# GNN kernel: edge-ranking prefix split into two early runs, and the GAT row write-out shared between the Scalar engine and GpSimd

A Trainium2 kernel in raw Bass, reviewed for correctness before it was run.

## The reference

~~~python
import numpy as np
import jax
import jax.numpy as jnp
def _softmax(x, axis=-1):
    return jax.nn.softmax(x, axis=axis)
def _gelu(x):
    return jax.nn.gelu(x, approximate=True)
def _silu(x):
    return jax.nn.silu(x)
def _sigmoid(x):
    return jax.nn.sigmoid(x)
def _layernorm(x, axis=-1, eps=1e-05):
    m = jnp.mean(x, axis=axis, keepdims=True)
    v = jnp.var(x, axis=axis, keepdims=True)
    return (x - m) / jnp.sqrt(v + eps)
def _scatter_add(tgt, idx, src, axis=0):
    return tgt.at[idx].add(src)
def _segment_sum(src, seg, n):
    return jax.ops.segment_sum(src, seg, n)
kernel_name = 'mk_gnn_resnorm_d2_gnn_r16_10d177'
def setup_inputs(seed: int=0):
    np.random.seed(seed)
    _w = jnp.asarray
    def _rec_inputs():
        import jax
        import jax.numpy as jnp
        _gk = jax.random.key(seed)
        x = -0.000202 + 1 * jax.random.normal(jax.random.fold_in(_gk, 1), (6250, 128), jnp.float32)
        _s = jax.random.randint(jax.random.fold_in(_gk, 2), (100000,), 0, 6250, jnp.int32)
        _d = jax.random.randint(jax.random.fold_in(_gk, 3), (100000,), 0, 6250, jnp.int32)
        _loop = jnp.arange(6250, dtype=jnp.int32)
        src = jnp.concatenate([_s, _d, _loop])
        dst = jnp.concatenate([_d, _s, _loop])
        _o = jnp.argsort(dst, stable=True)
        src = src[_o]
        dst = dst[_o]
        edge_type_4 = jax.random.randint(jax.random.fold_in(_gk, 12), (206250,), 0, 4, jnp.int32)
        edge_weight = jax.random.uniform(jax.random.fold_in(_gk, 13), (206250,), jnp.float32, 0.0, 0.999999)
        return (x, src, dst, edge_type_4, edge_weight)
    x, src, dst, edge_type_4, edge_weight = _rec_inputs()
    def _L0_gnn_setup():
        import jax, jax.numpy as jnp
        import numpy as np
        N_TYPES = 4
        NEG_SLOPE = 0.01
        def _conv(x, row, col, edge_type, edge_weight, W, b):
            N = x.shape[0]
            deg = jax.ops.segment_sum(jnp.ones(col.shape[0], dtype=x.dtype), col, num_segments=N)
            deg_inv_sqrt = jnp.where(deg > 0, deg ** (-0.5), jnp.zeros((), x.dtype))
            norm = deg_inv_sqrt[row] * deg_inv_sqrt[col] * edge_weight
            xw = jnp.einsum('ni,tio->tno', x, W)
            x_j = xw[edge_type, col] * norm[:, None]
            out = jax.ops.segment_sum(x_j, row, num_segments=N) + b
            return jax.nn.leaky_relu(out, negative_slope=NEG_SLOPE)
        key = jax.random.key(seed)
        ks = jax.random.split(key, 10)
        N, d, E = (3125, 128, 625000)
        x = jax.random.normal(ks[0], (N, d), dtype=jnp.float32)
        edge_index = jax.random.randint(ks[1], (2, E), 0, N, dtype=jnp.int64 if jax.config.jax_enable_x64 else jnp.int32)
        edge_type = jax.random.randint(ks[2], (E,), 0, N_TYPES)
        edge_attr = jax.random.uniform(ks[3], (E,), dtype=jnp.float32)
        bound = float(np.sqrt(6.0 / (d + d)))
        W1 = jax.random.uniform(ks[4], (N_TYPES, d, d), minval=-bound, maxval=bound, dtype=jnp.float32)
        W2 = jax.random.uniform(ks[5], (N_TYPES, d, d), minval=-bound, maxval=bound, dtype=jnp.float32)
        W3 = jax.random.uniform(ks[6], (N_TYPES, d, d), minval=-bound, maxval=bound, dtype=jnp.float32)
        b1 = jnp.zeros((d,), jnp.float32)
        b2 = jnp.zeros((d,), jnp.float32)
        b3 = jnp.zeros((d,), jnp.float32)
        return {'x': x, 'edge_index': edge_index, 'edge_type': edge_type, 'edge_attr': edge_attr, 'W1': W1, 'b1': b1, 'W2': W2, 'b2': b2, 'W3': W3, 'b3': b3}
    _L0_gnn_all = _L0_gnn_setup()
    _L0_gnn_in = {k: v for k, v in _L0_gnn_all.items() if k in ('W1', 'b1', 'W2', 'b2', 'W3', 'b3')}
    del _L0_gnn_all
    def _L1_gnn_setup():
        import jax, jax.numpy as jnp
        import numpy as np
        N_NODES = 3125
        N_EDGES = 100000
        IN_CH = 128
        OUT_CH = 64
        HEADS = 2
        NEG_SLOPE = 0.2
        key = jax.random.key(seed)
        ks = jax.random.split(key, 8)
        x = jax.random.normal(ks[0], (N_NODES, IN_CH), dtype=jnp.float32)
        edge_index = jax.random.randint(ks[1], (2, N_EDGES), 0, N_NODES, dtype=jnp.int64)
        edge_weight = jax.random.uniform(ks[2], (N_EDGES,), dtype=jnp.float32)
        W = jax.random.normal(ks[3], (IN_CH, HEADS * OUT_CH), dtype=jnp.float32) * (1.0 / np.sqrt(IN_CH))
        att_src = jax.random.normal(ks[4], (HEADS, OUT_CH), dtype=jnp.float32) * (1.0 / np.sqrt(OUT_CH))
        att_dst = jax.random.normal(ks[5], (HEADS, OUT_CH), dtype=jnp.float32) * (1.0 / np.sqrt(OUT_CH))
        bias = jnp.zeros((HEADS * OUT_CH,), dtype=jnp.float32)
        return {'x': x, 'edge_index': edge_index, 'edge_weight': edge_weight, 'W': W, 'att_src': att_src, 'att_dst': att_dst, 'bias': bias}
    _L1_gnn_all = _L1_gnn_setup()
    _L1_gnn_in = {k: v for k, v in _L1_gnn_all.items() if k in ('W', 'att_src', 'att_dst', 'bias')}
    del _L1_gnn_all
    return {'x': x, 'src': src, 'dst': dst, 'edge_type_4': edge_type_4, 'edge_weight': edge_weight, 'L0_gnn_W1': _L0_gnn_in['W1'], 'L0_gnn_b1': _L0_gnn_in['b1'], 'L0_gnn_W2': _L0_gnn_in['W2'], 'L0_gnn_b2': _L0_gnn_in['b2'], 'L0_gnn_W3': _L0_gnn_in['W3'], 'L0_gnn_b3': _L0_gnn_in['b3'], 'L1_gnn_W': _L1_gnn_in['W'], 'L1_gnn_att_src': _L1_gnn_in['att_src'], 'L1_gnn_att_dst': _L1_gnn_in['att_dst'], 'L1_gnn_bias': _L1_gnn_in['bias']}
def reference(x, src, dst, edge_type_4, edge_weight, L0_gnn_W1, L0_gnn_b1, L0_gnn_W2, L0_gnn_b2, L0_gnn_W3, L0_gnn_b3, L1_gnn_W, L1_gnn_att_src, L1_gnn_att_dst, L1_gnn_bias):
    import jax
    import jax.numpy as jnp
    def _L0_gnn_ref(x, edge_index, edge_type, edge_attr, W1, b1, W2, b2, W3, b3):
        import jax, jax.numpy as jnp
        import numpy as np
        N_TYPES = 4
        NEG_SLOPE = 0.01
        def _conv(x, row, col, edge_type, edge_weight, W, b):
            N = x.shape[0]
            deg = jax.ops.segment_sum(jnp.ones(col.shape[0], dtype=x.dtype), col, num_segments=N)
            deg_inv_sqrt = jnp.where(deg > 0, deg ** (-0.5), jnp.zeros((), x.dtype))
            norm = deg_inv_sqrt[row] * deg_inv_sqrt[col] * edge_weight
            xw = jnp.einsum('ni,tio->tno', x, W)
            x_j = xw[edge_type, col] * norm[:, None]
            out = jax.ops.segment_sum(x_j, row, num_segments=N) + b
            return jax.nn.leaky_relu(out, negative_slope=NEG_SLOPE)
        row, col = (edge_index[0], edge_index[1])
        z1 = _conv(x, row, col, edge_type, edge_attr, W1, b1)
        z2 = _conv(z1, row, col, edge_type, edge_attr, W2, b2)
        z3 = _conv(z2, row, col, edge_type, edge_attr, W3, b3)
        return (x + z1 + z2 + z3) / 4
    def _L1_gnn_ref(x, edge_index, edge_weight, W, att_src, att_dst, bias):
        import jax, jax.numpy as jnp
        import numpy as np
        N_NODES = 3125
        N_EDGES = 100000
        IN_CH = 128
        OUT_CH = 64
        HEADS = 2
        NEG_SLOPE = 0.2
        x_masked = x * (x != 0.0).astype(x.dtype)
        n = x.shape[0]
        xp = (x_masked @ W).reshape(n, HEADS, OUT_CH)
        loops = jnp.arange(n, dtype=edge_index.dtype)
        src = jnp.concatenate([edge_index[0], loops])
        dst = jnp.concatenate([edge_index[1], loops])
        a_src = jnp.einsum('nhc,hc->nh', xp, att_src)
        a_dst = jnp.einsum('nhc,hc->nh', xp, att_dst)
        alpha = jax.nn.leaky_relu(a_src[src] + a_dst[dst], NEG_SLOPE)
        m = jax.ops.segment_max(alpha, dst, num_segments=n)
        e = jnp.exp(alpha - m[dst])
        s = jax.ops.segment_sum(e, dst, num_segments=n)
        alpha = e / (s[dst] + 1e-16)
        msg = alpha[:, :, None] * xp[src]
        out = jax.ops.segment_sum(msg, dst, num_segments=n)
        return out.reshape(n, HEADS * OUT_CH) + bias
    edge_index = jnp.stack([src, dst])
    x = _layernorm(x + _L0_gnn_ref(x, edge_index, edge_type_4, edge_weight, L0_gnn_W1, L0_gnn_b1, L0_gnn_W2, L0_gnn_b2, L0_gnn_W3, L0_gnn_b3), axis=-1)
    x = _layernorm(x + _L1_gnn_ref(x, edge_index, edge_weight, L1_gnn_W, L1_gnn_att_src, L1_gnn_att_dst, L1_gnn_bias), axis=-1)
    return x
_drawn_inputs = setup_inputs
def setup_inputs(seed=0):
    import zlib
    import numpy as np
    out = dict(_drawn_inputs(seed))
    spreads = {'L0_gnn_b1': (0.0, 0.486),
     'L0_gnn_b2': (0.0, 2.0),
     'L0_gnn_b3': (0.0, 2.0),
     'L1_gnn_bias': (0.0, 0.1)}
    factors = {'edge_weight': 8.0,
     'L0_gnn_W1': 4.376,
     'L0_gnn_W2': 8.0,
     'L0_gnn_W3': 8.0,
     'L1_gnn_att_src': 3.029,
     'L1_gnn_att_dst': 4.972}
    for name, (base, spread) in spreads.items():
        noise = np.random.default_rng([zlib.crc32(name.encode()), seed]).standard_normal(out[name].shape)
        drawn = base * np.exp(spread * noise) if base else spread * noise
        out[name] = jnp.asarray(drawn.astype(out[name].dtype))
    for name, factor in factors.items():
        out[name] = (out[name] * factor).astype(out[name].dtype)
    return out
~~~

## The kernel before

This version passed the check below.

Parts that the change does not touch are left out, as marked.

~~~python
from contextlib import ExitStack
import concourse.bass as bass
from concourse import mybir
F32, BF16 = mybir.dt.float32, mybir.dt.bfloat16
I32, U32, U8 = mybir.dt.int32, mybir.dt.uint32, mybir.dt.uint8
ALU = mybir.AluOpType
ACT = mybir.ActivationFunctionType
AX = mybir.AxisListType
P = 128
N_NODES, D, N_EDGES, N_TYPES, HEADS = 6250, 128, 206250, 4, 2
HC = D // HEADS
NB = -(-N_NODES // P)
FULL, REST = N_NODES // P, N_NODES % P
PAD_NODE = NB * P
NBINS = NB + 1
COLS = -(-N_EDGES // P)
LAST_COLS = N_EDGES - (P - 1) * COLS
SCATTER = 31
EARLY = 4 * (2 * SCATTER)
ACT_BINS = 30
HIST = 13
EDGES_PAD = P * COLS
BIG = 2.0 ** 100
NO_NODE = -1.0
class Plan:
    def __init__(self, tiles, part, ring):
        self.tiles, self.part, self.ring = tiles, part, ring
        per = tiles * P
        most = (N_EDGES + NB * (per - 1)) // per
# ... lines 30 to 34 left out
GCN = Plan(tiles=1, part=10, ring=3)
GAT = Plan(tiles=4, part=1, ring=6)
ROW = HEADS * (HC + 1) + HEADS
GAT_W = ROW + HEADS
C = 7
CHUNKS = [slice(c * C, (c + 1) * C) for c in range(NB // C)]
class Step:
    def __init__(self, plan, base, i=None):
        self.plan, self.base, self.i = plan, base, i
    def live(self, lag):
        return self.i is not None or 0 <= self.base + lag < self.plan.steps
# ... lines 46 to 50 left out
    def landed(self, lag, earlier=0, dmas=1):
        c = 16 * dmas * ((self.base + lag) // self.plan.ring + 1 + earlier)
        return c if self.i is None else self.i * (16 * dmas) + c
def run_steps(eng, plan, behind, ahead, body):
    whole = (plan.steps - ahead - behind) // plan.ring
    start, end = behind, behind + whole * plan.ring
# ... lines 57 to 66 left out
class Chain:
    def __init__(self, eng, sem):
        self.eng, self.sem, self.n = eng, sem, 0
    def __call__(self, ins):
        ins.then_inc(self.sem, 1)
        self.n += 1
        self.eng.wait_ge(self.sem, self.n)
    def loose(self, ins):
        ins.then_inc(self.sem, 1)
        self.n += 1
        self.eng.wait_ge(self.sem, self.n - 1)
def gnn_kernel(nc, x, src, dst, etype, weight, w1, b1, w2, b2, w3, b3, w_gat, att_src, att_dst,
               bias_gat, out):
    ctx = ExitStack()
    with ctx:
        def sb(name, shape, dt=F32, scope=ctx):
            return scope.enter_context(nc.sbuf_tensor(name, shape, dt))
        def sem(name):
            return ctx.enter_context(nc.semaphore(name))
        gcn_slots = nc.dram_tensor("gcn_slots", [P * GCN.slots, 3], F32).ap()
        by_dst = [nc.dram_tensor(f"by_dst_{n}", [EDGES_PAD + GAT.tiles * P, 1], dt).ap()
                  for n, dt in (("src", I32), ("dst", F32))]
        gcn_table = nc.dram_tensor("gcn_table", [NB * P * N_TYPES, D], F32).ap()
        gat_table = nc.dram_tensor("gat_table", [NB * P + 1, ROW], F32).ap()
        iota = sb("iota", [P, P])
        iota_b = sb("iota_b", [P, P], BF16)
        ident = sb("ident", [P, P])
        before = sb("before", [P, P])
        ones = sb("ones", [P, P])
        zeros = sb("zeros", [P, COLS], BF16)
        w_all = sb("w_all", [P, 3, N_TYPES * D])
        w_att = sb("w_att", [P, D])
        w_row = sb("w_row", [P, GAT_W])
        row_one = sb("row_one", [P, GAT_W])
        att_tmp = sb("att_tmp", [P, 2, D])
        bias = sb("bias", [P, 4, D])
        att = sb("att", [P, 2, D])
        inv_deg = sb("inv_deg", [P, NB])
        deg_mask = sb("deg_mask", [P, NB])
        falls_i = sb("falls_i", [1, 1], I32)
        gcn_block = sb("gcn_block", [1, GCN.groups], I32)
        gat_block = sb("gat_block", [1, GAT.groups], I32)
        gat_edge = sb("gat_edge", [1, GAT.groups], I32)
# ... lines 110 to 154 left out
        T, R = GAT.tiles, GAT.ring
# ... lines 156 to 174 left out
        bank = [ctx.enter_context(nc.psum_tensor(f"bank{k}", [P, 512], F32)) for k in range(4)]
        wide = ctx.enter_context(nc.psum_tensor("wide", [P, 2, HEADS, T, P], F32))
# ... lines 177 to 185 left out
        s_pass, s_pass2 = sem("s_pass"), sem("s_pass2")
        s_place = sem("s_place")
        s_stg = [sem(f"s_stg{h}") for h in range(2)]
        s_sct = [sem(f"s_sct{h}") for h in range(2)]
        s_pair, s_pair_stage, s_paired = sem("s_pair"), sem("s_pair_stage"), sem("s_paired")
        s_falls, s_falls2, s_falls3 = sem("s_falls"), sem("s_falls2"), sem("s_falls3")
# ... lines 192 to 195 left out
                                          for n in ("s_stage", "s_ghot", "s_gpe", "s_gadd"))
        s_z = [sem(f"s_z{l}") for l in range(4)]
        s_tT = [sem(f"s_tT{l}") for l in range(4)]
        s_tc = [sem(f"s_tc{l}") for l in range(4)]
        s_tm = [sem(f"s_tm{l}") for l in range(4)]
        s_tr = [sem(f"s_tr{l}") for l in range(4)]
        s_tw = [sem(f"s_tw{k}") for k in range(4)]
        s_ln, s_ln2 = sem("s_ln"), sem("s_ln2")
        s_row = sem("s_row")
        s_gtw = sem("s_gtw")
        s_el = [sem(f"s_el{k}") for k in range(R)]
        sa = {n: sem(f"sa_{n}") for n in ("lo", "miss", "cand", "T", "hotT", "scale", "node", "p", "msg",
                                          "pv", "add", "max", "m1", "m2", "m3", "m4", "m5", "e1", "e2",
                                          "e3", "part1", "part2", "part3", "part4")}
        s_ag = [sem(f"s_ag{k}") for k in range(R)]
        s_apart = sem("s_apart")
        s_fin, s_out = sem("s_fin"), sem("s_out")
        cut = -(-GCN.groups // 4)
        begun_parts = [(bank[k][0:1, 0:min(cut, GCN.groups - n * cut)],
                        slice(n * cut, min((n + 1) * cut, GCN.groups)))
                       for n, k in enumerate((0, 5, 6, 7))]
        def sum_of(g):
            return bank[g // 4][:, g % 4 * D:(g % 4 + 1) * D]
        def spread(ap, shape):
            return ap.to_broadcast(shape)
        block = ctx.enter_context(nc.Block())
        TABLE_TURNS = [NB] * 4
        def tw_before(layer, k):
            return layer * len(range(k, NB, 4))
        @block.sync
        def _(sp):
# ... lines 227 to 244 left out
            for l, b in enumerate((b1, b2, b3, bias_gat)):
                sp.dma_start(bias[:, l, :], b.partition_broadcast(P)).then_inc(s_in["bias"], 16)
            for l, a in enumerate((att_src, att_dst)):
                sp.dma_start(att[:, l, :], a.rearrange("h c -> (h c)").partition_broadcast(P)
                             ).then_inc(s_in["att"], 16)
# ... lines 250 to 259 left out
            def write_table(layer, table):
                for b in range(NB):
                    k = b % 4
                    sp.wait_ge(s_tr[layer], b + 1)
                    width = table.shape[1]
                    sp.dma_start(table[b * P:(b + 1) * P, :],
                                 rows[:, k, 0:width]).then_inc(s_tw[k], 16)
            gcn_wide = gcn_table.rearrange("(n t) f -> n (t f)", t=N_TYPES)
            write_table(0, gcn_wide)
            for h in range(2):
                sp.wait_ge(s_sct[h], 16 * SCATTER * (COLS // (2 * SCATTER)))
            sp.dma_start(gcn_rec[:, :, :].rearrange("p t k -> p (t k)"),
                         gcn_slots.rearrange("(p t) k -> p (t k)", p=P)).then_inc(s_recs_load, 16)
            write_table(1, gcn_wide)
            write_table(2, gcn_wide)
            sp.wait_ge(s_row, 1)
            sp.dma_start(gat_table[NB * P:, :], row_one[0:1, 0:ROW]).then_inc(s_gtw, 16)
            for c, cs in enumerate(CHUNKS):
                sp.wait_ge(s_tr[3], (c + 1) * C)
                sp.dma_start(gat_table[0:NB * P, :].rearrange("(b p) w -> p b w", p=P)[:, cs, :], acc[:, cs, 0:ROW]
                             ).then_inc(s_gtw, 16)
            sp.wait_ge(s_paired, 1)
            def body(q):
                if not q.live(0):
                    return
                e = sp.value_load(gat_edge[0:1, bass.ds(q.at(0), 1)], min_val=0, max_val=EDGES_PAD)
                if q.live(-R):
                    wait_apart(sp, sa["cand"], q.at(-R, 1, 1), s_apart)
# ... lines 288 to 291 left out
            run_steps(sp, GAT, R, 0, body)
            for c, cs in enumerate(CHUNKS):
                sp.wait_ge(s_fin, c + 1)
                full = min(cs.stop, FULL)
                sp.dma_start(out[cs.start * P:full * P, :].rearrange("(b p) f -> p b f", p=P),
                             xs[:, cs.start:full, :]).then_inc(s_out, 16)
            sp.dma_start(out[FULL * P:, :], xs[0:REST, FULL, :]).then_inc(s_out, 16)
            sp.wait_ge(s_out, 16 * (len(CHUNKS) + 1))
        @block.gpsimd
        def _(pool):
            nc.gpsimd.iota(iota[:, :], [[1, P]], base=0, channel_multiplier=0,
                           allow_small_or_imprecise_dtypes=True)
            nc.gpsimd.iota(iota_b[:, :], [[1, P]], base=0, channel_multiplier=0,
                           allow_small_or_imprecise_dtypes=True)
            nc.gpsimd.iota(iota_n[:, :], [[1, GCN.groups]], base=0, channel_multiplier=0,
                           allow_small_or_imprecise_dtypes=True)
            nc.gpsimd.memset(ones[:, :], 1.0).then_inc(s_const, 1)
            pool.wait_ge(s_const, 1)
            nc.gpsimd.affine_select(out=ident[:, :], in_=ones[:, :], compare_op=ALU.is_equal, fill=0.0,
                                    base=0, pattern=[[1, P]], channel_multiplier=-1)
            nc.gpsimd.affine_select(out=before[:, :], in_=ones[:, :], compare_op=ALU.is_gt, fill=0.0,
                                    base=0, pattern=[[1, P]], channel_multiplier=-1).then_inc(s_const, 1)
            nc.gpsimd.memset(gcn_rec[:, :, :], 0.0).then_inc(s_empty, 1)
            pool.wait_ge(s_empty, 1)
            nc.gpsimd.memset(gcn_rec[:, :, 1:2], NO_NODE).then_inc(s_empty, 1)
            pool.wait_ge(s_seed, 48)
            with pool.Fori(0, COLS // (2 * SCATTER)) as i:
                for h in range(2):
                    wait_apart(pool, s_stg[h], i * 2 + 2, s_apart)
                    for c in range(SCATTER):
                        pool.indirect_dma_start(
                            out=gcn_slots, out_offset=bass.IndirectOffsetOnAxis(
                                ap=at_stage[h][:, c:c + 1], axis=0),
                            in_=rec_stage[h][:, c * 3:(c + 1) * 3], in_offset=None,
                        ).then_inc(s_sct[h], 16)
            pool.wait_ge(s_falls3, 1)
            pool.wait_ge(s_place, 3)
            for h in range(2):
                pool.wait_ge(s_sct[h], 16 * SCATTER * (COLS // (2 * SCATTER)))
            fell = pool.value_load(falls_i[0:1, 0:1], min_val=0, max_val=P)
            with pool.If(fell < 1):
                for n, tile in enumerate((src_i, dst_f)):
                    pool.dma_start(by_dst[n][0:EDGES_PAD, 0].rearrange("(p c) -> p c", p=P), tile[:, :]
                                   ).then_inc(s_pair, 16)
                pool.wait_ge(s_pair, 32)
            with pool.Else():
                with pool.Fori(0, COLS // SCATTER) as i:
                    at = bass.ds(i * SCATTER, SCATTER)
                    pool.tensor_copy(at_stage[0][:, :], place_u[1][:, at]).then_inc(s_pair_stage, 1)
                    for n, tile in enumerate((src_i, dst_f)):
                        pool.tensor_copy(pair_stage[n][:, :], tile[:, at]).then_inc(s_pair_stage, 1)
                    wait_apart(pool, s_pair_stage, i * 3 + 3, s_apart)
                    for n in range(2):
                        for c in range(SCATTER):
                            pool.indirect_dma_start(
                                out=by_dst[n], out_offset=bass.IndirectOffsetOnAxis(
                                    ap=at_stage[0][:, c:c + 1], axis=0),
                                in_=pair_stage[n][:, c:c + 1], in_offset=None,
                            ).then_inc(s_pair, 16)
                    wait_apart(pool, s_pair, i * (32 * SCATTER) + 32 * SCATTER, s_apart)
            pool.sem_inc(s_paired, 1)
            def gather_gcn(layer):
                for k in range(4):
# ... lines 355 to 357 left out
                    for t in range(GCN.step_tiles):
                        pool.indirect_dma_start(
                            out=g_rows[:, q.slot(0), t, :], out_offset=None, in_=gcn_table,
                            in_offset=bass.IndirectOffsetOnAxis(
                                ap=g_idx[:, q.slot(0), t:t + 1], axis=0),
                        ).then_inc(s_g[q.slot(0) * GCN.step_tiles + t], 16)
                run_steps(pool, GCN, 0, 0, body)
            for layer in range(3):
                gather_gcn(layer)
            pool.wait_ge(s_gtw, 16 * (len(CHUNKS) + 1))
            def body(q):
                if not q.live(0):
                    return
                if q.live(-R):
                    wait_apart(pool, sa["msg"], q.at(-R, 1, 1), s_apart)
                wait_apart(pool, s_el[q.slot(0)], q.landed(0, 0, 2), s_apart)
                for t in range(T):
                    pool.indirect_dma_start(
                        out=a_rows[:, q.slot(0), t, :], out_offset=None, in_=gat_table,
                        in_offset=bass.IndirectOffsetOnAxis(ap=a_edge[0][:, q.slot(0), t:t + 1].bitcast(U32), axis=0),
                    ).then_inc(s_ag[q.slot(0)], 16)
            run_steps(pool, GAT, R, 0, body)
        @block.scalar
        def _(act):
            act.wait_ge(s_const, 2)
            act.wait_ge(s_key, 1)
            unread = lo_hot[:, :, :, :].rearrange("p h c n -> p h (c n)")
            for n, b in enumerate(range(1, ACT_BINS + 1)):
                if n >= 2:
                    act.wait_ge(s_below, n - 1)
                nc.scalar.activation(unread[:, n % 2, 0:COLS], block_of[0][:, :], ACT.Relu,
                                     bias=iota[:, b:b + 1], scale=-1.0,
                                     accum_out=below[:, b + 1:b + 2]).then_inc(s_below, 1)
            act.wait_ge(s_place, 1)
            def stage(i, h):
                col = i * (2 * SCATTER) + h * SCATTER
                nc.scalar.copy(at_stage[h][:, :], place_u[0][:, bass.ds(col, SCATTER)]).then_inc(s_stg[h], 1)
                nc.scalar.copy(rec_stage[h][:, :].rearrange("p (c k) -> p c k", k=3),
                               gcn_src[:, bass.ds(col, SCATTER), :]).then_inc(s_stg[h], 1)
            for h in range(2):
                stage(0, h)
            turns = COLS // (2 * SCATTER)
            early, middle = EARLY // (2 * SCATTER), turns // 2
            for first, end in ((1, early), (early, middle), (middle, turns)):
                if first == early:
                    act.wait_ge(s_place, 2)
                with act.Fori(first, end) as i:
                    for h in range(2):
                        act.wait_ge(s_sct[h], i * (16 * SCATTER))
                        stage(i, h)
                if end == middle:
                    act.wait_ge(s_sqrt, 1)
                    nc.scalar.sqrt(inv_deg[:, :], inv_deg[:, :]).then_inc(s_sqrt, 1)
            def table(layer):
                for b in range(NB):
                    act.wait_ge(s_tT[layer], b + 1)
                    nc.scalar.copy(nodeT[:, b % 2, :], bank[4 + b % 2][:, 0:P]
                                   ).then_inc(s_tc[layer], 1)
                    if b >= 1:
                        row(layer, b - 1)
                row(layer, NB - 1)
            def row(layer, b):
                act.wait_ge(s_tm[layer], b + 1)
                if b >= 4 or layer:
                    act.wait_ge(s_tw[b % 4], 16 * (tw_before(layer, b % 4) + b // 4))
                nc.scalar.activation(rows[:, b % 4, :], bank[2 + b % 2][:, :], ACT.Copy,
                                     scale=inv_deg[:, b:b + 1]).then_inc(s_tr[layer], 1)
            table(1)
            table(2)
            def ln_sqrt(n):
                cs = CHUNKS[n % len(CHUNKS)]
                act.wait_ge(s_ln, n + 1)
                nc.scalar.sqrt(mv[:, cs, 1], mv[:, cs, 1]).then_inc(s_ln2, 1)
            for c in range(len(CHUNKS) + 2):
                if c < len(CHUNKS):
                    ln_sqrt(c)
                if c >= 2:
                    for b in range((c - 2) * C, (c - 1) * C):
                        act.wait_ge(s_tT[3], b + 1)
                        nc.scalar.copy(nodeT[:, b % 2, :], bank[4 + b % 2][:, 0:P]
                                       ).then_inc(s_tc[3], 1)
            def body(q):
                if q.live(1):
                    act.wait_ge(sa["max"], q.at(1, 1, 1))
                    nc.scalar.activation(a_hotT[:, q.slot(1), :, :], wide[:, q.slot(1) % 2, 0, :, :],
                                         ACT.Identity, bias=1.0, scale=1.0 / BIG).then_inc(sa["hotT"], 1)
                if q.live(3):
                    j, w = q.slot(3), q.slot(3) % 2
                    act.wait_ge(sa["miss"], q.at(3, 1, 1))
                    nc.scalar.activation(a_hot[:, j, :, :], a_miss[:, j, :, :], ACT.Identity,
                                         bias=1.0, scale=-1.0)
                    if q.live(1):
                        act.wait_ge(sa["T"], q.at(1, 1, 1))
                    act.wait_ge(s_ag[j], q.landed(3, 0, T))
                    for t in range(T):
                        for h in range(HEADS):
                            last = nc.scalar.activation(
                                a_cand[:, w, h, t, :], a_miss[:, j, t, :], ACT.Identity, scale=-BIG,
                                bias=a_rows[:, j, t, ROW - HEADS + h:ROW - HEADS + h + 1])
                    last.then_inc(sa["cand"], 1)
                if q.live(1):
                    act.wait_ge(sa["m4"], q.at(1, 1, 1))
                    nc.scalar.activation(a_scale[:, q.slot(1), :], a_drop[:, q.slot(1), :], ACT.Exp
                                         ).then_inc(sa["scale"], 1)
                if q.live(0):
                    act.wait_ge(sa["e3"], q.at(0, 1, 1))
                    nc.scalar.activation(a_p[:, q.slot(0), :, :], a_l[:, q.slot(0), :, :], ACT.Exp
                                         ).then_inc(sa["p"], 1)
# ... lines 466 to 501 left out
)
# ... lines 503 to 505 left out
            def table(layer, node, w, evicted):
                def product(b):
                    pe.wait_ge(s_tc[layer], b + 1)
                    if b >= 2:
                        pe.wait_ge(s_tr[layer], b - 1)
                    nc.tensor.matmul(bank[2 + b % 2][:, 0:w.shape[1]], nodeT[:, b % 2, :], w,
                                     start=True, stop=True).then_inc(s_tm[layer], 1)
                for b in range(NB):
                    pe.wait_ge(s_z[layer], b + 1 if layer else 1)
                    if b >= 2:
                        pe.wait_ge(s_tc[layer], b - 1)
# ... lines 517 to 582 left out
        def _(dve):
            V = nc.vector
# ... lines 585 to 590 left out
            V.memset(pads[0][:, :], PAD_NODE)
            V.memset(pads[1][:, :], float(PAD_NODE)).then_inc(s_fill, 1)
            V.memset(dst_next[:, :], PAD_NODE).then_inc(s_fill, 1)
            V.memset(below[:, 0:2], 0.0).then_inc(s_fill, 1)
            V.memset(zeros[:, :], 0.0).then_inc(s_fill, 1)
            def split(node_i, s, lo):
                chain(V.tensor_scalar(tmp_i[:, :], node_i[:, :], 7, None, ALU.logical_shift_right))
                chain(V.tensor_copy(block_of[s][:, :], tmp_i[:, :]))
                if s == 0:
                    dve.sem_inc(s_key, 1)
                chain(V.tensor_scalar(tmp_i[:, :], node_i[:, :], P - 1, None, ALU.bitwise_and))
                chain(V.tensor_scalar(rank[:, :], block_of[s][:, :], float(NB), -4.0 * P,
                                      ALU.is_equal, ALU.mult))
                chain(V.tensor_tensor(lo, tmp_i[:, :], rank[:, :], ALU.add))
            def early_ranks(key, n):
                masks = [mask[:, k * n:(k + 1) * n] for k in range(3)]
                ranks = [rank[:, k * n:(k + 1) * n] for k in range(2)]
                for b in range(NBINS + 2):
                    if b < NBINS:
                        chain.loose(V.tensor_scalar(masks[b % 3], key[:, 0:n], float(b), None,
                                                    ALU.is_equal))
                    else:
                        dve.wait_ge(s_chain, chain.n)
                    if 0 <= b - 1 < NBINS:
                        chain.loose(V.tensor_tensor_scan(ranks[(b - 1) % 2], masks[(b - 1) % 3],
                                                         zeros[:, 0:n], bins[:, 6, b - 1:b],
                                                         ALU.add, ALU.add))
                    if b >= 2:
                        r = ranks[b % 2]
                        chain.loose(V.copy_predicated(place[:, 0:n], masks[(b - 2) % 3], r))
                        chain.loose(V.tensor_copy(bins[:, 6, b - 2:b - 1], r[:, n - 1:n]))
                dve.wait_ge(s_chain, chain.n)
            def slot_numbers(plan, cs):
                number = place_u[0][:, cs]
                chain(V.tensor_copy(number, place[:, cs]))
                chain(V.tensor_scalar(tmp_i[:, cs], number.bitcast(I32), 7, None, ALU.logical_shift_right))
                chain(V.tensor_copy(rank[:, cs], tmp_i[:, cs]))
                chain(V.tensor_scalar(tmp_i[:, cs], number.bitcast(I32), P - 1, None, ALU.bitwise_and))
                chain(V.tensor_copy(place[:, cs], tmp_i[:, cs]))
                chain(V.scalar_tensor_tensor(number, place[:, cs], float(plan.slots), rank[:, cs],
                                             ALU.mult, ALU.add))
            def places(s, plan):
                key = block_of[s]
                for b in range(0 if s else ACT_BINS, NBINS):
                    chain(V.tensor_scalar(mask[:, :], key[:, :], float(b), None, ALU.is_equal, ALU.add,
                                          accum_out=bins[:, 0, b:b + 1]))
                if s == 0:
                    dve.wait_ge(s_below, ACT_BINS)
                    lowest = bins[:, 0, 0:ACT_BINS]
                    chain(V.scalar_tensor_tensor(lowest, below[:, 1:ACT_BINS + 1], -2.0,
                                                 below[:, 0:ACT_BINS], ALU.mult, ALU.add))
                    chain(V.tensor_tensor(lowest, lowest, below[:, 2:], ALU.add))
                dve.sem_inc(s_pre, 1)
                dve.wait_ge(s_pfx, s + 1)
                per = plan.tiles * P
                lower, total = bank[1][:, 0:NBINS], bank[1][:, 64:64 + NBINS]
                chain(V.tensor_scalar(bins[:, 1, :], total, float(per - 1), None, ALU.add))
                chain(V.tensor_copy(bins_i[:, :], bins[:, 1, :]))
                chain(V.tensor_scalar(bins_i[:, :], bins_i[:, :], plan.shift, None, ALU.logical_shift_right))
                chain(V.tensor_copy(bins[:, 2, :], bins_i[:, :]))
                chain(V.tensor_tensor_scan(bins[:, 3, :], bins[:, 2, :], zeros[:, 0:NBINS], 0.0,
                                           ALU.add, ALU.add))
                chain(V.tensor_tensor(bins[:, 4, :], bins[:, 3, :], bins[:, 2, :], ALU.subtract))
                if s == 0:
                    chain(V.tensor_scalar(bins[:, 5, :], bins[:, 4, :], float(per), -1.0,
                                          ALU.mult, ALU.add))
                else:
                    chain(V.tensor_tensor_scan(bins[:, 3, :], total, zeros[:, 0:NBINS], -1.0,
                                               ALU.add, ALU.add))
                    chain(V.tensor_tensor(bins[:, 5, :], bins[:, 3, :], total, ALU.subtract))
                    chain(V.scalar_tensor_tensor(bins[:, 1, :], bins[:, 4, :], -float(per), bins[:, 5, :],
                                                 ALU.mult, ALU.add))
                    chain(V.tensor_scalar(bins[:, 1, :], bins[:, 1, :], 1.0, None, ALU.add))
                    chain(V.tensor_copy(bins[:, 7, 0:1], bins[:, 1, 0:1]))
                    chain(V.tensor_tensor(bins[:, 7, 1:], bins[:, 1, 1:], bins[:, 1, 0:NBINS - 1],
                                          ALU.subtract))
                dve.sem_inc(s_scol, 1)
                chain(V.tensor_tensor(bins[:, 6, :], bins[:, 5, :], lower, ALU.add))
                if s == 0:
                    early_ranks(key, EARLY)
                    slot_numbers(plan, slice(0, EARLY))
                    dve.sem_inc(s_place, 1)
                rest = slice(0 if s else EARLY, COLS)
                for b in range(NBINS):
                    chain(V.tensor_scalar(mask[:, rest], key[:, rest], float(b), None, ALU.is_equal))
                    chain(V.tensor_tensor_scan(rank[:, rest], mask[:, rest], zeros[:, rest],
                                               bins[:, 6, b:b + 1], ALU.add, ALU.add))
                    chain(V.copy_predicated(place[:, rest], mask[:, rest], rank[:, rest]))
                if s == 0:
                    slot_numbers(plan, rest)
                else:
                    chain(V.tensor_copy(place_u[s][:, :], place[:, :]))
                dve.sem_inc(s_place, 1)
                dve.wait_ge(s_scol2, s + 1)
                chain(V.tensor_copy(start_col[:, 0:s + 1], bank[0][0:NB, 500:501 + s]))
                chain(V.tensor_scalar(passed[:, :], iota_n[0:NB, :], start_col[:, 0:1], None, ALU.is_ge))
                dve.sem_inc(s_pass, 1)
                dve.wait_ge(s_pass2, s + 1)
                if s == 0:
                    for ps, at in begun_parts:
                        chain(V.tensor_scalar(gcn_block[:, at], ps, -1.0, None, ALU.add))
                else:
                    begun = bank[0][:, 0:GAT.groups]
                    chain(V.tensor_scalar(gat_block[:, :], begun[0:1, :], -1.0, None, ALU.add))
                    chain(V.tensor_scalar(gat_base[:, :], begun, float(P), -float(P), ALU.mult, ALU.add))
                    chain(V.scalar_tensor_tensor(passed[0:1, 0:GAT.groups], iota_n[0:1, 0:GAT.groups],
                                                 float(per), bank[5][0:1, 0:GAT.groups],
# ... lines 698 to 736 left out
            def row0(b):
                dve.wait_ge(s_tm[0], b + 1)
                if b >= 4:
                    dve.wait_ge(s_tw[b % 4], 16 * (b // 4))
                V.tensor_scalar(rows[:, b % 4, :], bank[2 + b % 2][:, :], inv_deg[:, b:b + 1], None,
                                ALU.mult).then_inc(s_tr[0], 1)
            for b in range(NB):
                dve.wait_ge(s_tT[0], b + 1)
# ... lines 745 to 748 left out
            row0(NB - 1)
            places(1, GAT)
            dve.wait_ge(s_in["next"], 16)
            chain(V.tensor_copy(dst_f[:, :], dst_i[:, :]))
            chain(V.tensor_tensor(place[:, 0:COLS - 1], dst_f[:, 0:COLS - 1], dst_f[:, 1:], ALU.is_gt))
            chain(V.tensor_reduce(falls[:, 0:1], place[:, 0:COLS - 1], AX.X, ALU.max))
            chain(V.tensor_copy(falls[:, 1:2], dst_next[:, :]))
            chain(V.tensor_tensor(falls[:, 2:3], dst_f[:, COLS - 1:], falls[:, 1:2], ALU.is_gt))
            chain(V.tensor_tensor(falls[:, 3:4], falls[:, 0:1], falls[:, 2:3], ALU.max))
            dve.sem_inc(s_falls, 1)
            dve.wait_ge(s_falls2, 1)
            chain(V.tensor_copy(falls_i[:, :], bank[3][0:1, 0:1]))
            dve.sem_inc(s_falls3, 1)
            dve.wait_ge(s_in["w"], 64)
            dve.wait_ge(s_in["att"], 32)
            chain(V.memset(w_row[:, :], 0.0))
            chain(V.memset(row_one[:, :], 0.0))
            V.tensor_copy(w_row[:, 0:HEADS * (HC + 1)].rearrange("p (h c) -> p h c", h=HEADS)[:, :, 0:HC],
                          w_att[:, :].rearrange("p (h c) -> p h c", h=HEADS))
            V.memset(row_one[:, 0:HEADS * (HC + 1)].rearrange("p (h c) -> p h c", h=HEADS)[:, :, HC:], 1.0)
            chain(V.tensor_tensor(att_tmp[:, :, :], spread(w_att[:, :].unsqueeze(1), [P, 2, D]),
                                  att[:, :, :], ALU.mult))
            chain(V.tensor_reduce(w_row[:, ROW - HEADS:].rearrange("p (s h) -> p s h", s=2),
                                  att_tmp[:, :, :].rearrange("p s (h c) -> p s h c", h=HEADS),
                                  AX.X, ALU.add))
            dve.sem_inc(s_row, 1)
            dve.wait_ge(s_paired, 1)
            for h in range(2):
                dve.wait_ge(s_sct[h], 16 * SCATTER * (COLS // (2 * SCATTER)))
            dve.wait_ge(s_recs_load, 16)
            dve.wait_ge(s_in["bias"], 64)
            sums = acc[:, :, 0:D]
            def blocks_of(ap):
                _, values = nc.values_load_multi_w_load_instructions(
                    ap, engines=(mybir.EngineType.DVE,), min_val=0, max_val=NB - 1,
                    skip_runtime_bounds_check_because="a count of 1 to NB begun blocks, less one")
                return values
            def layer_gcn(layer):
# ... lines 787 to 826 left out
            def ln_stats(cs, eps):
# ... lines 828 to 833 left out
                chain(V.tensor_scalar(mv[:, cs, 1], mv[:, cs, 1], eps, None, ALU.add))
                dve.sem_inc(s_ln, 1)
            def ln_apply(cs, n):
                dve.wait_ge(s_ln2, n + 1)
                chain(V.reciprocal(mv[:, cs, 1], mv[:, cs, 1]))
                for b in range(cs.start, cs.stop):
                    last = V.tensor_scalar(xs[:, b, :], xs[:, b, :], mv[:, b, 0:1], mv[:, b, 1:2],
                                           ALU.subtract, ALU.mult)
                chain(last)
            for c in range(len(CHUNKS) + 2):
                if c < len(CHUNKS):
                    cs = CHUNKS[c]
                    next_z(2, cs)
                    chain(V.tensor_tensor(xs[:, cs, :], xs[:, cs, :], z[:, cs, :], ALU.add))
                    ln_stats(cs, 16.0 * 1e-5)
                if 0 <= c - 1 < len(CHUNKS):
                    cs = CHUNKS[c - 1]
                    ln_apply(cs, c - 1)
                    chain(V.scalar_tensor_tensor(z[:, cs, :], xs[:, cs, :], 0.0, xs[:, cs, :],
                                                 ALU.not_equal, ALU.mult))
                    dve.sem_inc(s_z[3], C)
                if c >= 2:
                    for b in range((c - 2) * C, (c - 1) * C):
                        dve.wait_ge(s_tm[3], b + 1)
                        V.tensor_tensor(acc[:, b, :], bank[2 + b % 2][:, 0:GAT_W], row_one[:, :], ALU.add
                                        ).then_inc(s_tr[3], 1)
            dve.wait_ge(s_tr[3], NB)
            acc_v = acc[:, :, 0:HEADS * (HC + 1)].rearrange("p b (h c) -> p b h c", h=HEADS)
            V.tensor_copy(state[:, :, 0, :], acc[:, :, ROW - HEADS:ROW])
            chain(V.tensor_copy(state[:, :, 1, :], acc[:, :, ROW:]))
            first = z[:, :, 0:HEADS]
            chain(V.tensor_tensor(first, state[:, :, 0, :], state[:, :, 1, :], ALU.add))
            chain(V.scalar_tensor_tensor(state[:, :, 2, :], first, 0.2, first, ALU.mult, ALU.max))
            dve.sem_inc(sa["add"], 1)
            chain(V.tensor_tensor(xs[:, :, :], xs[:, :, :], spread(bias[:, 3, :].unsqueeze(1), [P, NB, D]),
                                  ALU.add))
            def body(q):
# ... lines 871 to 981 left out
_INS = ["x", "src", "dst", "edge_type_4", "edge_weight", "L0_gnn_W1", "L0_gnn_b1", "L0_gnn_W2",
        "L0_gnn_b2", "L0_gnn_W3", "L0_gnn_b3", "L1_gnn_W", "L1_gnn_att_src", "L1_gnn_att_dst",
        "L1_gnn_bias"]
def kernel(**inputs):
# ... lines 986 to 991 left out
    for name in _INS:
        a = _np.ascontiguousarray(inputs[name])
        arrays[f"in_{name}"] = a
        args.append(nc.dram_tensor(f"in_{name}", a.shape, _mybir.dt.from_np(a.dtype),
                                   kind="ExternalInput").ap())
    out = nc.dram_tensor("out_x", (N_NODES, D), F32, kind="ExternalOutput").ap()
# ... lines 998 to 1001 left out
~~~

## The change

The change starts the edge scatter sooner by ranking one 62-column turn first, then four more, then the rest, so the Scalar engine can stage the first turn while the Vector engine continues ranking. It also takes the GAT projection's PSUM evacuation off the Vector engine: the Scalar engine copies each block into `acc`, and GpSimd writes the constant ones columns per chunk before the table DMA. The wide `row_one` addend becomes a one-partition zero `pad_row`, and the Scalar engine computes one histogram bin fewer.

~~~diff
--- before.py
+++ after.py
@@ -15,10 +15,11 @@
 NBINS = NB + 1
 COLS = -(-N_EDGES // P)
 LAST_COLS = N_EDGES - (P - 1) * COLS
 SCATTER = 31
-EARLY = 4 * (2 * SCATTER)
-ACT_BINS = 30
+TURN = 2 * SCATTER
+EARLY = (1, 4)
+ACT_BINS = 29
 HIST = 13
 EDGES_PAD = P * COLS
 BIG = 2.0 ** 100
 NO_NODE = -1.0
@@ -96,9 +97,9 @@
         zeros = sb("zeros", [P, COLS], BF16)
         w_all = sb("w_all", [P, 3, N_TYPES * D])
         w_att = sb("w_att", [P, D])
         w_row = sb("w_row", [P, GAT_W])
-        row_one = sb("row_one", [P, GAT_W])
+        pad_row = sb("pad_row", [1, ROW])
         att_tmp = sb("att_tmp", [P, 2, D])
         bias = sb("bias", [P, 4, D])
         att = sb("att", [P, 2, D])
         inv_deg = sb("inv_deg", [P, NB])
@@ -201,8 +202,9 @@
         s_tr = [sem(f"s_tr{l}") for l in range(4)]
         s_tw = [sem(f"s_tw{k}") for k in range(4)]
         s_ln, s_ln2 = sem("s_ln"), sem("s_ln2")
         s_row = sem("s_row")
+        s_one = sem("s_one")
         s_gtw = sem("s_gtw")
         s_el = [sem(f"s_el{k}") for k in range(R)]
         sa = {n: sem(f"sa_{n}") for n in ("lo", "miss", "cand", "T", "hotT", "scale", "node", "p", "msg",
                                           "pv", "add", "max", "m1", "m2", "m3", "m4", "m5", "e1", "e2",
@@ -213,8 +215,9 @@
         cut = -(-GCN.groups // 4)
         begun_parts = [(bank[k][0:1, 0:min(cut, GCN.groups - n * cut)],
                         slice(n * cut, min((n + 1) * cut, GCN.groups)))
                        for n, k in enumerate((0, 5, 6, 7))]
+        acc_v = acc[:, :, 0:HEADS * (HC + 1)].rearrange("p b (h c) -> p b h c", h=HEADS)
         def sum_of(g):
             return bank[g // 4][:, g % 4 * D:(g % 4 + 1) * D]
         def spread(ap, shape):
             return ap.to_broadcast(shape)
@@ -266,17 +269,17 @@
                                  rows[:, k, 0:width]).then_inc(s_tw[k], 16)
             gcn_wide = gcn_table.rearrange("(n t) f -> n (t f)", t=N_TYPES)
             write_table(0, gcn_wide)
             for h in range(2):
-                sp.wait_ge(s_sct[h], 16 * SCATTER * (COLS // (2 * SCATTER)))
+                sp.wait_ge(s_sct[h], 16 * SCATTER * (COLS // TURN))
             sp.dma_start(gcn_rec[:, :, :].rearrange("p t k -> p (t k)"),
                          gcn_slots.rearrange("(p t) k -> p (t k)", p=P)).then_inc(s_recs_load, 16)
             write_table(1, gcn_wide)
             write_table(2, gcn_wide)
             sp.wait_ge(s_row, 1)
-            sp.dma_start(gat_table[NB * P:, :], row_one[0:1, 0:ROW]).then_inc(s_gtw, 16)
+            sp.dma_start(gat_table[NB * P:, :], pad_row[:, :]).then_inc(s_gtw, 16)
             for c, cs in enumerate(CHUNKS):
-                sp.wait_ge(s_tr[3], (c + 1) * C)
+                sp.wait_ge(s_one, c + 1)
                 sp.dma_start(gat_table[0:NB * P, :].rearrange("(b p) w -> p b w", p=P)[:, cs, :], acc[:, cs, 0:ROW]
                              ).then_inc(s_gtw, 16)
             sp.wait_ge(s_paired, 1)
             def body(q):
@@ -314,9 +317,9 @@
             nc.gpsimd.memset(gcn_rec[:, :, :], 0.0).then_inc(s_empty, 1)
             pool.wait_ge(s_empty, 1)
             nc.gpsimd.memset(gcn_rec[:, :, 1:2], NO_NODE).then_inc(s_empty, 1)
             pool.wait_ge(s_seed, 48)
-            with pool.Fori(0, COLS // (2 * SCATTER)) as i:
+            with pool.Fori(0, COLS // TURN) as i:
                 for h in range(2):
                     wait_apart(pool, s_stg[h], i * 2 + 2, s_apart)
                     for c in range(SCATTER):
                         pool.indirect_dma_start(
@@ -324,11 +327,11 @@
                                 ap=at_stage[h][:, c:c + 1], axis=0),
                             in_=rec_stage[h][:, c * 3:(c + 1) * 3], in_offset=None,
                         ).then_inc(s_sct[h], 16)
             pool.wait_ge(s_falls3, 1)
-            pool.wait_ge(s_place, 3)
+            pool.wait_ge(s_place, len(EARLY) + 2)
             for h in range(2):
-                pool.wait_ge(s_sct[h], 16 * SCATTER * (COLS // (2 * SCATTER)))
+                pool.wait_ge(s_sct[h], 16 * SCATTER * (COLS // TURN))
             fell = pool.value_load(falls_i[0:1, 0:1], min_val=0, max_val=P)
             with pool.If(fell < 1):
                 for n, tile in enumerate((src_i, dst_f)):
                     pool.dma_start(by_dst[n][0:EDGES_PAD, 0].rearrange("(p c) -> p c", p=P), tile[:, :]
@@ -363,8 +366,11 @@
                         ).then_inc(s_g[q.slot(0) * GCN.step_tiles + t], 16)
                 run_steps(pool, GCN, 0, 0, body)
             for layer in range(3):
                 gather_gcn(layer)
+            for c, cs in enumerate(CHUNKS):
+                pool.wait_ge(s_tr[3], (c + 1) * C)
+                nc.gpsimd.memset(acc_v[:, cs, :, HC:], 1.0).then_inc(s_one, 1)
             pool.wait_ge(s_gtw, 16 * (len(CHUNKS) + 1))
             def body(q):
                 if not q.live(0):
                     return
@@ -389,19 +395,20 @@
                                      bias=iota[:, b:b + 1], scale=-1.0,
                                      accum_out=below[:, b + 1:b + 2]).then_inc(s_below, 1)
             act.wait_ge(s_place, 1)
             def stage(i, h):
-                col = i * (2 * SCATTER) + h * SCATTER
+                col = i * TURN + h * SCATTER
                 nc.scalar.copy(at_stage[h][:, :], place_u[0][:, bass.ds(col, SCATTER)]).then_inc(s_stg[h], 1)
                 nc.scalar.copy(rec_stage[h][:, :].rearrange("p (c k) -> p c k", k=3),
                                gcn_src[:, bass.ds(col, SCATTER), :]).then_inc(s_stg[h], 1)
             for h in range(2):
                 stage(0, h)
-            turns = COLS // (2 * SCATTER)
-            early, middle = EARLY // (2 * SCATTER), turns // 2
-            for first, end in ((1, early), (early, middle), (middle, turns)):
-                if first == early:
-                    act.wait_ge(s_place, 2)
+            turns = COLS // TURN
+            middle = turns // 2
+            runs = [(1, sum(EARLY), 2), (sum(EARLY), middle, len(EARLY) + 1), (middle, turns, 0)]
+            for first, end, places in runs:
+                if places:
+                    act.wait_ge(s_place, places)
                 with act.Fori(first, end) as i:
                     for h in range(2):
                         act.wait_ge(s_sct[h], i * (16 * SCATTER))
                         stage(i, h)
@@ -427,16 +434,23 @@
             def ln_sqrt(n):
                 cs = CHUNKS[n % len(CHUNKS)]
                 act.wait_ge(s_ln, n + 1)
                 nc.scalar.sqrt(mv[:, cs, 1], mv[:, cs, 1]).then_inc(s_ln2, 1)
+            def gat_row(b):
+                act.wait_ge(s_tm[3], b + 1)
+                nc.scalar.copy(acc[:, b, :], bank[2 + b % 2][:, 0:GAT_W]).then_inc(s_tr[3], 1)
             for c in range(len(CHUNKS) + 2):
                 if c < len(CHUNKS):
                     ln_sqrt(c)
                 if c >= 2:
-                    for b in range((c - 2) * C, (c - 1) * C):
+                    chunk = range((c - 2) * C, (c - 1) * C)
+                    for b in chunk:
                         act.wait_ge(s_tT[3], b + 1)
                         nc.scalar.copy(nodeT[:, b % 2, :], bank[4 + b % 2][:, 0:P]
                                        ).then_inc(s_tc[3], 1)
+                        if b > chunk.start:
+                            gat_row(b - 1)
+                    gat_row(chunk.stop - 1)
             def body(q):
                 if q.live(1):
                     act.wait_ge(sa["max"], q.at(1, 1, 1))
                     nc.scalar.activation(a_hotT[:, q.slot(1), :, :], wide[:, q.slot(1) % 2, 0, :, :],
@@ -601,14 +615,15 @@
                 chain(V.tensor_scalar(tmp_i[:, :], node_i[:, :], P - 1, None, ALU.bitwise_and))
                 chain(V.tensor_scalar(rank[:, :], block_of[s][:, :], float(NB), -4.0 * P,
                                       ALU.is_equal, ALU.mult))
                 chain(V.tensor_tensor(lo, tmp_i[:, :], rank[:, :], ALU.add))
-            def early_ranks(key, n):
+            def early_ranks(key, cs):
+                n = cs.stop - cs.start
                 masks = [mask[:, k * n:(k + 1) * n] for k in range(3)]
                 ranks = [rank[:, k * n:(k + 1) * n] for k in range(2)]
                 for b in range(NBINS + 2):
                     if b < NBINS:
-                        chain.loose(V.tensor_scalar(masks[b % 3], key[:, 0:n], float(b), None,
+                        chain.loose(V.tensor_scalar(masks[b % 3], key[:, cs], float(b), None,
                                                     ALU.is_equal))
                     else:
                         dve.wait_ge(s_chain, chain.n)
                     if 0 <= b - 1 < NBINS:
@@ -616,9 +631,9 @@
                                                          zeros[:, 0:n], bins[:, 6, b - 1:b],
                                                          ALU.add, ALU.add))
                     if b >= 2:
                         r = ranks[b % 2]
-                        chain.loose(V.copy_predicated(place[:, 0:n], masks[(b - 2) % 3], r))
+                        chain.loose(V.copy_predicated(place[:, cs], masks[(b - 2) % 3], r))
                         chain.loose(V.tensor_copy(bins[:, 6, b - 2:b - 1], r[:, n - 1:n]))
                 dve.wait_ge(s_chain, chain.n)
             def slot_numbers(plan, cs):
                 number = place_u[0][:, cs]
@@ -666,12 +681,14 @@
                                           ALU.subtract))
                 dve.sem_inc(s_scol, 1)
                 chain(V.tensor_tensor(bins[:, 6, :], bins[:, 5, :], lower, ALU.add))
                 if s == 0:
-                    early_ranks(key, EARLY)
-                    slot_numbers(plan, slice(0, EARLY))
-                    dve.sem_inc(s_place, 1)
-                rest = slice(0 if s else EARLY, COLS)
+                    for n, turns in enumerate(EARLY):
+                        cs = slice(sum(EARLY[0:n]) * TURN, sum(EARLY[0:n + 1]) * TURN)
+                        early_ranks(key, cs)
+                        slot_numbers(plan, cs)
+                        dve.sem_inc(s_place, 1)
+                rest = slice(0 if s else sum(EARLY) * TURN, COLS)
                 for b in range(NBINS):
                     chain(V.tensor_scalar(mask[:, rest], key[:, rest], float(b), None, ALU.is_equal))
                     chain(V.tensor_tensor_scan(rank[:, rest], mask[:, rest], zeros[:, rest],
                                                bins[:, 6, b:b + 1], ALU.add, ALU.add))
@@ -761,21 +778,20 @@
             dve.sem_inc(s_falls3, 1)
             dve.wait_ge(s_in["w"], 64)
             dve.wait_ge(s_in["att"], 32)
             chain(V.memset(w_row[:, :], 0.0))
-            chain(V.memset(row_one[:, :], 0.0))
+            chain(V.memset(pad_row[:, :], 0.0))
             V.tensor_copy(w_row[:, 0:HEADS * (HC + 1)].rearrange("p (h c) -> p h c", h=HEADS)[:, :, 0:HC],
                           w_att[:, :].rearrange("p (h c) -> p h c", h=HEADS))
-            V.memset(row_one[:, 0:HEADS * (HC + 1)].rearrange("p (h c) -> p h c", h=HEADS)[:, :, HC:], 1.0)
             chain(V.tensor_tensor(att_tmp[:, :, :], spread(w_att[:, :].unsqueeze(1), [P, 2, D]),
                                   att[:, :, :], ALU.mult))
             chain(V.tensor_reduce(w_row[:, ROW - HEADS:].rearrange("p (s h) -> p s h", s=2),
                                   att_tmp[:, :, :].rearrange("p s (h c) -> p s h c", h=HEADS),
                                   AX.X, ALU.add))
             dve.sem_inc(s_row, 1)
             dve.wait_ge(s_paired, 1)
             for h in range(2):
-                dve.wait_ge(s_sct[h], 16 * SCATTER * (COLS // (2 * SCATTER)))
+                dve.wait_ge(s_sct[h], 16 * SCATTER * (COLS // TURN))
             dve.wait_ge(s_recs_load, 16)
             dve.wait_ge(s_in["bias"], 64)
             sums = acc[:, :, 0:D]
             def blocks_of(ap):
@@ -839,9 +855,9 @@
                 for b in range(cs.start, cs.stop):
                     last = V.tensor_scalar(xs[:, b, :], xs[:, b, :], mv[:, b, 0:1], mv[:, b, 1:2],
                                            ALU.subtract, ALU.mult)
                 chain(last)
-            for c in range(len(CHUNKS) + 2):
+            for c in range(len(CHUNKS) + 1):
                 if c < len(CHUNKS):
                     cs = CHUNKS[c]
                     next_z(2, cs)
                     chain(V.tensor_tensor(xs[:, cs, :], xs[:, cs, :], z[:, cs, :], ALU.add))
@@ -851,15 +867,9 @@
                     ln_apply(cs, c - 1)
                     chain(V.scalar_tensor_tensor(z[:, cs, :], xs[:, cs, :], 0.0, xs[:, cs, :],
                                                  ALU.not_equal, ALU.mult))
                     dve.sem_inc(s_z[3], C)
-                if c >= 2:
-                    for b in range((c - 2) * C, (c - 1) * C):
-                        dve.wait_ge(s_tm[3], b + 1)
-                        V.tensor_tensor(acc[:, b, :], bank[2 + b % 2][:, 0:GAT_W], row_one[:, :], ALU.add
-                                        ).then_inc(s_tr[3], 1)
             dve.wait_ge(s_tr[3], NB)
-            acc_v = acc[:, :, 0:HEADS * (HC + 1)].rearrange("p b (h c) -> p b h c", h=HEADS)
             V.tensor_copy(state[:, :, 0, :], acc[:, :, ROW - HEADS:ROW])
             chain(V.tensor_copy(state[:, :, 1, :], acc[:, :, ROW:]))
             first = z[:, :, 0:HEADS]
             chain(V.tensor_tensor(first, state[:, :, 0, :], state[:, :, 1, :], ALU.add))
~~~

## The check

The check is the build for the chip, then a run in the instruction-level simulator with its race detector on. The run must end, and the outputs must be finite and agree with the reference within bounds. The ways it can end:

A. it passes
B. a data race: two accesses to the same memory (SBUF, PSUM or DRAM) that nothing orders, a PSUM bank conflict among them
C. a semaphore race: a wait that different increments can meet, or an increment or clear that is not ordered with a wait and can change what the wait sees
D. deadlock or hang: instructions wait on each other for ever, whether the build finds the cycle, the simulator stops, or the run times out
E. NaN or inf turns up in an output or on the way
F. wrong values: finite, but they differ from the reference by more than the check allows
G. a read of memory that was never written or still holds another tile's data, or an access out of bounds
H. the build refuses the kernel: no space, an operand or instruction that the hardware rules do not allow, or a check of the builder such as low-precision accumulation
I. the chip stops the program with an error

## The review, before the run

**GAT rows in `acc` (most risk).** The writers are now the Scalar engine, `nc.scalar.copy(acc[:, b, :], bank[2 + b % 2][:, 0:GAT_W])`, and GpSimd, `memset(acc_v[:, cs, :, HC:], 1.0)`.
- GpSimd waits for `s_tr[3] >= (c + 1) * C`, so each memset follows the seven copies of its chunk.
- SP waits for `s_one >= c + 1` before its table DMA, so it reads the finished chunk.
- The Vector engine's earlier `next_z(2, cs)` reads of the same chunk precede `s_z[3]`. They reach the copy through transpose, `s_tT`, `s_tc`, product and `s_tm`.

**Least trusted place.** The Vector engine waits only for `s_tr[3] >= NB`, not for `s_one`, and then reads `acc` while the last memset may still run.
- With HC = 64, the memset touches columns 64 and 129. The `state` copies read 130–131 and 132–133, so no byte is shared. Only a checker that merges strided ranges would object.
- Later updates of `acc_v` depend on gathered rows. GpSimd issues those gathers after `s_gtw >= 128`, which follows every memset and table DMA.

**PSUM banks 2 and 3.** `product(b)` waits for `s_tr[3] >= b - 1`, so `gat_row(b - 2)` has released the bank. The Scalar engine now increments that semaphore at copy completion. GAT-phase TensorE work is downstream of the gathers, hence of all 49 evacuations.

**Deadlock at a chunk edge.** PE's full order is not shown; take the worst case, where `product(b)` follows the next transpose.
- `gat_row(6)` then needs the transpose of block 7, and so `s_z[3] >= 8`.
- The Vector engine supplies this in its iteration 2, after `ln_apply(…, 1)`, which needs `s_ln2 >= 2`.
- The Scalar engine issued `ln_sqrt(1)` in its iteration 1 and issues `ln_sqrt(2)` before any chunk 0 row, so nothing loops back.
- Block 7's transpose needs `s_tc >= 6`, and seven copies are already queued ahead.
- At the end, the Vector engine's range of 8 iterations still publishes all seven chunks. The Scalar engine's range of 9 evacuates them.

**Early ranking.** COLS = 1612 = 26 × 62. The slices are 0:62, 62:310 and 310:1612.
- The larger pass uses 744 mask and 496 rank columns, which fit.
- `early_ranks` writes each bin's last rank back to `bins[:, 6, …]`, so the second pass and the rest continue the count.
- The closing `dve.wait_ge(s_chain, chain.n)` drains the loose instructions before scratch is reused. The three-mask, two-rank rotation does not depend on n.

**`s_place`.** The increments are 1, 2 (early), 3 (rest) and 4 (second sort).
- The Scalar engine waits for 1 before turn 0, 2 before turns 1–4 and 3 before turns 5–12. GpSimd waits for `len(EARLY) + 2` = 4.
- Staging reads columns disjoint from those still being ranked. The square root still runs at `end == middle` = 13.
- A wait on `s_place` in elided code could be stale, but none is visible.

**`ACT_BINS = 29`.** Functions 1–29 fill `below` columns 2–30, and the second difference yields bins 0–28. The Vector engine's loop begins at 29. `below[:, 2:]` has the right width if the hidden allocation uses `ACT_BINS + 2`. The sums are small integers, exact in fp32.

**Pad row.** Its ones columns become zero. Padding edges miss every block, so either value is multiplied by a zero one-hot weight. The pad memset is chained before `s_row`.

**Legality.** GpSimd touches only SBUF here, respecting the Trainium skill's "PSUM — Partial Sum Buffer" page. The Scalar engine may read fp32 PSUM. The memset pattern has partition plus at most three free dimensions. SBUF use does not grow, and one semaphore is added.

**Uninitialised reads.** The copy fills all 134 columns of each block from a product 134 wide.

Chances: A 86%, B 5%, C 1%, D 2%, E 0.5%, F 2.5%, G 1%, H 1.5%, I 0.5%.

Forecast: A.

## The result

The version passed the check.

## Why

The result is a pass. The only tool evidence is that pass, and the earlier version's pass. The account below is read from the code and does not rest on runs with parts removed.

**Write-out of the GAT rows.**
- A block of `acc` now has three parties: the Scalar engine's copy, the GpSimd memset and SP's table DMA.
- GpSimd waits with `pool.wait_ge(s_tr[3], (c + 1) * C)`, and SP waits with `sp.wait_ge(s_one, c + 1)`. Each chunk therefore goes copy, ones, DMA.
- The counts match. Each chunk makes six `gat_row(b - 1)` calls under `if b > chunk.start` and one `gat_row(chunk.stop - 1)`, which is 7, and 49 over seven chunks.
- Without the trailing call, a chunk would give six increments and `s_tr[3]` could not reach `NB`, which the Vector engine waits for. SP left on `s_tr[3]` could have sent rows before their ones were written (both not run).

**The unguarded overlap.**
- The Vector engine passes `dve.wait_ge(s_tr[3], NB)` without waiting for `s_one`.
- HC is 64 and ROW is 132. The memset writes columns 64 and 129, and the `state` copies read 130 to 133. No byte is shared.
- A read of column 129 there would have had nothing to order it (not run).

**Banks 2 and 3.** `product(b)` waits for `s_tr[layer] >= b - 1`. One engine raises that count in block order, so block b − 2 has left the bank that block b overwrites.

**Chunk edges.**
- In the less favourable PE order, `gat_row` of a chunk's last block needs the next chunk's `s_z[3]`.
- In Scalar iteration c, the rows belong to chunk c − 2. The next chunk, c − 1, is published in Vector iteration c, which needs `s_ln2 >= c`. The Scalar engine supplied that in iteration c − 1.
- Taking rows of chunk c itself in iteration c would have closed a circle under that PE order (not run).

**Ranking in pieces.**
- The slices are 0:62, 62:310 and 310:1612.
- Both `key[:, cs]` and `place[:, cs]` moved with the slice, while `r[:, n - 1:n]` stays relative to it. Each bin's running rank therefore carries over in `bins[:, 6, …]`.
- A leftover `place[:, 0:n]` would have overwritten the first columns and given wrong slots (not run).
- The `chain.loose` sequence keeps every dependence at least two instructions apart, or drains the chain first in the last two iterations, whatever n is.

**`s_place`.**
- The Scalar engine waits for 1, 2 and 3 before turns 0, 1 to 4 and 5 onward.
- The old value 2 before turn 5 would have let it read `place_u[0]` columns still being numbered (not run).
- GpSimd's wait for 4 is already implied by `pool.wait_ge(s_falls3, 1)`, because the Vector engine raises `s_falls3` after `places(1, GAT)`.

**Histogram.** Bin j needs `below` columns j to j + 2. Bins 0 to 28 use columns 0 to 30, which are two zeroed columns plus 29 activations. The Vector loop starts at 29.

**Not settled.** The pad row's ones columns became zeros. The code that weights padding edges is partly left out, so the pass shows the outputs stay within bounds but not by which step. The true PE order, the width of `below` and the later updates of `acc` are also in omitted lines.

## On a chip

No run on a chip is shown. The same-engine distance that `chain.loose` leaves, and bank hand-over from TensorE to the Scalar engine, rest on semaphore order read from the code. The Trainium skill's "VectorE: DVE Perf Modes" page reports stale reads between adjacent dependent Vector instructions with no wait, and that a semaphore or one intervening Vector instruction removed them in the cases measured; at a distance of two `chain.loose` has both, but this kernel has not been tried there.

## The review in hindsight

The forecast was right. The deciding steps were counting columns at the `state` copies (64 and 129 against 130 to 133) and tracing a chunk's last `gat_row` back through `s_z[3]` and `s_ln2` to a `ln_sqrt` already issued. Together they closed two of the places where work newly moved to other engines could have raced or hung.

Two steps were thinner. "Padding edges miss every block, so either value is multiplied by a zero one-hot weight" was stated as fact, although the weighting is only partly visible. "Later updates of `acc_v` depend on gathered rows" likewise rests on omitted lines.

The review gave GpSimd's changed `s_place` count correctly but did not note that `s_falls3` already covers it. A count too low would do no harm there, though one too high would hang; the Scalar engine's counts are sensitive to being too low.

## What to carry to other kernels

When an evacuation moves from one engine to two, recount the semaphore at every chunk edge and name, for each later reader or writer, which of the two writers it waits for. If it skips one, check with column numbers that the SBUF bytes are disjoint; in PSUM, two engines in one bank and quadrant collide even on disjoint columns. When a pass is split into slices, check which indices move with the slice, which stay relative to it, and which running value carries over. Then renumber every wait on the progress semaphore.
